# A change to a kernel

A Trainium2 kernel in Tile. Each change is traced through the code before it is run; then its result is given, and at the end why.

## The inputs

The reference program's inputs, by name, type and shape:

~~~text
x: float32 [2, 128, 256, 256]
L0_conv_W_qkv: float32 [384, 128]
L0_conv_W_out: float32 [128, 128]
L0_conv_rel_height: float32 [23, 32]
L0_conv_rel_width: float32 [23, 32]
L1_conv_w1: float32 [128, 128, 5, 1]
L1_conv_w3: float32 [128, 1, 3, 1]
L1_conv_w4: float32 [128, 3, 1, 8]
~~~

## The kernel

This version passes the check below. Parts that the changes do not touch are left out, as marked.

~~~python
from contextlib import ExitStack
import numpy as np
import concourse.bass as bass
import concourse.tile as tile
from concourse import mybir
from concourse._compat import with_exitstack
F32 = mybir.dt.float32
I32 = mybir.dt.int32
AF = mybir.ActivationFunctionType
ALU = mybir.AluOpType
AX = mybir.AxisListType
PSUM = bass.MemoryType.PSUM
DRAM = bass.MemoryType.DRAM
PE = mybir.EngineType.PE
P = 128
W = 256
HEADS = 4
DH = 32
NREL = 23
SCALE = DH ** -0.5
NEG = -1.0e30
NPAIR = 16
XC = 131
XW = 272
DEN_LOW, DEN_HIGH = 1.0e-24, 1.0e36
def host_constants():
    ident = np.eye(P, dtype=np.float32)
    gavg = np.zeros((P, P), np.float32)
    for g in range(P // 4):
        gavg[4 * g : 4 * g + 4, 4 * g : 4 * g + 4] = 0.25
    kb = np.zeros((HEADS, 32, 6, 10), np.float32)
    for c in range(10):
        kb[:, c, :, c] = 1.0
# ... lines 34 to 36 left out
    kb[:, 17, :, :4] = NEG
    flag = np.zeros((2, 4 * NPAIR * 4, 2, 4), np.float32)
    flag[0, :, 0] = 1.0
    flag[1, :, 1] = 1.0
    hot = np.zeros((HEADS, 32, 64), np.float32)
    for key in range(64):
        j, i = divmod(key, 6)
        if key < 60:
            if j < 6:
# ... lines 46 to 48 left out
            hot[:, 12 + i, key] = 1.0
        hot[:, 18, key] = 0.0 if j < 6 else NEG
        hot[:, 19, key] = 0.0 if 4 <= j < 10 else NEG
    keep = np.zeros((HEADS, 32, 2, 2), np.float32)
    for e in range(2):
        keep[:, 6 * e : 6 * e + 6, e, 0] = 1.0
# ... lines 55 to 57 left out
    for ch in range(P):
        sel[:, ch % 8, ch] = 1.0
    return {
        "c_ident": ident,
        "c_sel": sel.reshape(P, P),
        "c_gavg": gavg,
        "c_kb": kb.reshape(P, 60),
        "c_flag": flag.reshape(2, 4 * NPAIR, 32),
        "c_hot": hot.reshape(P, 64),
        "c_keep": keep.reshape(P, 4),
    }
class Norms:
    def __init__(self, nc, glob, small, gavg, ns):
        self.nc, self.glob, self.small, self.gavg, self.ns = nc, glob, small, gavg, ns
    def new(self, name, tag):
        return self.glob.tile([P, self.ns * 4, 6], F32, tag=tag, name=name)
    def chunk(self, st, n, t):
        for c in range(t.shape[1] // 2):
            self.nc.vector.bn_stats(
                st[:, n + c, :], t[:, 2 * c : 2 * c + 2, :].rearrange("p a w -> p (a w)")
            )
    def group(self, st, ps_pool, name):
        nc, glob, small, gavg = self.nc, self.glob, self.small, self.gavg
        mv = small.tile([P, 2], F32, tag="mv", name=f"mv_{name}")
        nc.vector.bn_aggr(mv, st.rearrange("p n k -> p (n k)"))
        pm = ps_pool.tile([P, 512], F32, tag="pj", name=f"pm_{name}")
        nc.tensor.matmul(pm[:, 0:1], gavg, mv[:, 0:1], start=True, stop=True)
        mean = glob.tile([P, 1], F32, tag=f"mean_{name}", name=f"mean_{name}")
        nc.vector.tensor_copy(mean, pm[:, 0:1])
        d = small.tile([P, 1], F32, tag="d", name=f"d_{name}")
        nc.vector.tensor_sub(d, mv[:, 0:1], mean)
        q = small.tile([P, 1], F32, tag="q", name=f"q_{name}")
        nc.vector.tensor_mul(q, d, d)
        nc.vector.tensor_add(q, q, mv[:, 1:2])
        pv = ps_pool.tile([P, 512], F32, tag="pj", name=f"pv_{name}")
        nc.tensor.matmul(pv[:, 0:1], gavg, q, start=True, stop=True)
        v = small.tile([P, 1], F32, tag="v", name=f"v_{name}")
        nc.vector.tensor_scalar(v, pv[:, 0:1], 1e-5, None, ALU.add)
        sd = small.tile([P, 1], F32, tag="sd", name=f"sd_{name}")
        nc.scalar.activation(sd, v, AF.Sqrt)
        r0 = small.tile([P, 1], F32, tag="r0", name=f"r0_{name}")
# ... lines 99 to 102 left out
        rstd = glob.tile([P, 1], F32, tag=f"rstd_{name}", name=f"rstd_{name}")
        nc.vector.reciprocal(rstd, r0)
        return mean, rstd
def attention_fast(tc, io, x1_d, norm, st_x, st_y, tags, ends):
    nc = tc.nc
    x = io["x"]
    NB, _, H, _ = x.shape
    NS = H // 8
    NU = 2 * NB * NS
    with ExitStack() as l0:
        cst = l0.enter_context(tc.tile_pool(name="f_cst", bufs=1))
        ps_pj = l0.enter_context(tc.tile_pool(name="f_pj", bufs=4, space=PSUM))
        ps_s = l0.enter_context(tc.tile_pool(name="f_s", bufs=1, space=PSUM))
        def cload(name, src, shape):
            t = cst.tile(shape, F32, tag=f"f_{name}", name=f"f_{name}")
            nc.sync.dma_start(t, src)
            return t
        wqkvT = cload("wqkvT", io["w_qkvT"], [P, 3 * P])
        woT = cload("woT", io["w_outT"], [P, P])
        hot = cload("hot", io["c_hot"], [P, 64])
        keep = cload("keep", io["c_keep"], [P, 4])
        wq_s = cst.tile([P, P], F32, tag="f_wq_s", name="f_wq_s")
        nc.scalar.mul(wq_s, wqkvT[:, 0:P], SCALE)
        wkT = wqkvT[:, P : 2 * P]
        wvT = wqkvT[:, 2 * P : 3 * P]
        xn = [cst.tile([P, 2, 2, XC, 6], F32, tag=f"f_xn{i}", name=f"f_xn{i}") for i in range(2)]
        kt = [
            [cst.tile([P, 2, XC, 6], F32, tag=f"f_kt{r}{i}", name=f"f_kt{r}{i}") for i in range(2)]
            for r in range(2)
        ]
        vt = cst.tile([P, NPAIR, HEADS, 2, 33], F32, tag="f_vt", name="f_vt")
        sc = [ps_s.tile([P, 512], F32, tag=f"s{h}", name=f"f_s{h}") for h in range(HEADS)]
        xq = cst.tile([P, 4, 4, 4, 2 * NPAIR], F32, tag="f_xq", name="f_xq")
        wb = cst.tile([P, 4, 4, HEADS, 32], F32, tag="f_wb", name="f_wb")
        for i in range(2):
            nc.gpsimd.memset(xn[i], 0.0)
            for r in range(2):
                nc.gpsimd.memset(kt[r][i], 0.0)
        nc.gpsimd.memset(vt, 0.0)
        for c in range(2):
            nc.gpsimd.memset(vt[64 * c : 64 * c + 64, :, :, c, 32:33], 1.0)
        nc.gpsimd.memset(wb, 0.0)
        with ExitStack() as setup:
            sp = setup.enter_context(tc.tile_pool(name="f_setup", bufs=6))
            wq_nat = sp.tile([P, P], F32, tag="wq_nat", name="f_wq_nat", bufs=1)
            nc.sync.dma_start(wq_nat, io["w_q"])
            relT = sp.tile([P, 2 * NREL], F32, tag="relT", name="f_relT", bufs=1)
            nc.sync.dma_start(relT, io["relT"])
            g_rel = sp.tile([P, HEADS, 2 * NREL], F32, tag="g_rel", name="f_g_rel", bufs=1)
            for h in range(HEADS):
                pg = ps_pj.tile([P, 512], F32, tag="pj", name=f"f_pg_{h}")
                nc.tensor.matmul(
                    pg[:, : 2 * NREL], wq_nat[32 * h : 32 * h + 32, :],
                    relT[32 * h : 32 * h + 32, :], start=True, stop=True,
                )
                nc.scalar.mul(g_rel[:, h, :], pg[:, : 2 * NREL], SCALE)
            for t in range(4):
                o = 11 - 2 * t
                nc.scalar.copy(wb[:, t, 0, :, 0:6], g_rel[:, :, o : o + 11 : 2])
                nc.scalar.copy(wb[:, t, 0, :, 6:12], g_rel[:, :, o : o + 11 : 2])
                for t1 in range(1, 4):
                    nc.scalar.copy(wb[:, t, t1, :, 0:12], wb[:, t, 0, :, 0:12])
                o = NREL + 11 - 2 * t
                for t2 in range(4):
                    nc.scalar.copy(wb[:, t2, t, :, 12:18], g_rel[:, :, o : o + 11 : 2])
            for s in range(NS):
                t = sp.tile([P, 8, W], F32, tag="sx", name=f"f_sx_0_{s}")
                nc.sync.dma_start(t, x[0, :, 8 * s : 8 * s + 8, :])
                norm.chunk(st_x[0], 4 * s, t)
        rawp = l0.enter_context(tc.tile_pool(name="f_raw", bufs=4))
        x1p = l0.enter_context(tc.tile_pool(name="f_x1", bufs=2))
        wk = l0.enter_context(tc.tile_pool(name="f_wk", bufs=2))
        raws, norms, qs, cfs, pts, ots, rcs = ({} for _ in range(7))
        def stats_chunk(b, c):
            t = rawp.tile([P, 4, W], F32, tag="sx", name=f"f_sx_{b}_{c}", bufs=2)
            nc.sync.dma_start(t, x[b, :, 4 * c : 4 * c + 4, :])
            norm.chunk(st_x[b], 2 * c, t)
        def load_rows(k):
            b, s = divmod(k, NS)
            t = rawp.tile([P, 10, W], F32, tag="raw", name=f"f_raw_{k}")
            n = min(10, H - 8 * s)
            nc.sync.dma_start(t[:, 0:n, :], x[b, :, 8 * s : 8 * s + n, :])
            raws[k] = t
        def normalise(k):
            b, s = divmod(k, NS)
            if s == 0:
                norms[b] = norm.group(st_x[b], ps_pj, f"x{b}")
                st_y[b] = norm.new(f"st_y{b}", tags[(2 * b + 2) % 3])
                if b + 1 < NB:
                    st_x[b + 1] = norm.new(f"st_x{b + 1}", tags[(2 * b + 1) % 3])
            mean, rstd = norms[b]
            cur, prev = xn[k % 2], xn[(k + 1) % 2]
            cells = cur.rearrange("p r c j i -> p (r c) j i")
            if s == 0:
                nc.gpsimd.memset(cells[:, :, :, 0:1], 0.0)
                lo = 0
            else:
                nc.gpsimd.tensor_copy(
                    cells[:, :, :, 0:2], prev.rearrange("p r c j i -> p (r c) j i")[:, :, :, 4:6]
                )
                lo = 1
            hi = min(10, H - 8 * s) // 2
            rows = raws[k].rearrange("p (i r) (j c) -> p c r j i", r=2, c=2)
            for c in range(2):
                nc.vector.tensor_scalar(
                    cur[:, :, c, 1:129, 1 + lo : 1 + hi], rows[:, c, :, :, lo:hi], mean, rstd,
                    ALU.subtract, ALU.mult,
                )
            if hi < 5:
                nc.gpsimd.memset(cells[:, :, :, 1 + hi : 6], 0.0)
            by_place = cells[:, :, 1:129, 1:5].rearrange("p a (m b) i -> p b i a m", b=4)
            for t2 in range(4):
                nc.gpsimd.tensor_copy(xq[:, t2], by_place[:, t2])
        def keys(u):
            k, r = divmod(u, 2)
            s = k % NS
            cur, prev, xt = kt[r][k % 2], kt[r][(k + 1) % 2], xn[k % 2]
            def part(c, lo, hi):
                n = hi - lo
                pk = ps_pj.tile([P, 512], F32, tag="pj", name=f"f_pk_{u}_{c}_{lo}")
                nc.tensor.matmul(
                    pk[:, : n * P], wkT, xt[:, r, c, 1:129, lo:hi], start=True, stop=True
                )
                nc.scalar.copy(
                    cur[:, c, 1:129, lo:hi], pk[:, : n * P].rearrange("p (j i) -> p j i", i=n)
                )
            if s > 0:
                nc.gpsimd.tensor_copy(cur[:, :, :, 0:2], prev[:, :, :, 4:6])
            parts = [(c, 0, 2) for c in range(2)] if s == 0 else []
            return [lambda p=p: part(*p) for p in parts + [(c, 2, 6) for c in range(2)]]
        def queries(u):
            k, r = divmod(u, 2)
            q = wk.tile([P, 2, 512], F32, tag="q", name=f"f_q_{u}")
            qs[u] = q
            def part(c):
                pq = ps_pj.tile([P, 512], F32, tag="pj", name=f"f_pq_{u}_{c}")
                nc.tensor.matmul(
                    pq, wq_s, xn[k % 2][:, r, c, 1:129, 1:5], start=True, stop=True
                )
                nc.scalar.copy(q[:, c, :], pq)
            return [lambda c=c: part(c) for c in range(2)]
        def coefficients(k, t2):
            if t2 == 0:
                cfs[k] = wk.tile([P, 4, NPAIR, 2, 4, 4], F32, tag="cf", name=f"f_cf_{k}")
            cf = cfs[k].rearrange("p a n e b t -> p e b t (a n)")
            bank = []
            def part(t1):
                if t1 == 0:
                    bank.append(ps_pj.tile([P, 512], F32, tag="pj", name=f"f_pa_{k}_{t2}"))
                pa = bank[0]
                nc.tensor.matmul(
                    pa[:, P * t1 : P * t1 + P], wb[:, t2, t1].rearrange("p h x -> p (h x)"),
                    xq[:, t2, t1].rearrange("p a m -> p (a m)"), start=True, stop=True,
                )
                if t1 == 3:
                    by_e = pa.rearrange("p (t m e) -> p e t m", t=4, e=2)
                    nc.scalar.activation(
                        cf[:, 0, t2], by_e[:, 0], AF.Identity, bias=keep[:, 1:2], scale=keep[:, 0:1]
                    )
                    nc.vector.tensor_scalar(
                        cf[:, 1, t2], by_e[:, 1], keep[:, 2:3], keep[:, 3:4], ALU.mult, ALU.add
                    )
            return [lambda t=t: part(t) for t in range(4)]
        def values(u, j):
            k, r = divmod(u, 2)
            xt = xn[k % 2].rearrange("p r c j i -> p r c (j i)")
            bank = []
            def part(n):
                if n == 0:
                    bank.append(ps_pj.tile([P, 512], F32, tag="pj", name=f"f_pv_{u}_{j}"))
                pv = bank[0]
                for c in range(2):
                    o = 48 * (4 * j + n)
                    nc.tensor.matmul(
                        pv[64 * c : 64 * c + 64, P * n : P * n + P], xt[:, r, c, o : o + 64], wvT,
                        start=True, stop=True,
                    )
                if n == 3:
                    for c in range(2):
                        rows = slice(64 * c, 64 * c + 64)
                        (nc.vector.tensor_copy if c else nc.scalar.copy)(
                            vt[rows, 4 * j : 4 * j + 4, :, c, 0:32],
                            pv[rows].rearrange("p (n h d) -> p n h d", n=4, h=HEADS),
                        )
            return [lambda n=n: part(n) for n in range(4)]
        def biases(u):
            k, r = divmod(u, 2)
            for h in range(HEADS):
                rows = slice(32 * h, 32 * h + 32)
                for c in range(2):
                    nc.tensor.matmul(
                        sc[h][64 * c : 64 * c + 64, :], hot[rows, :],
                        cfs[k].rearrange("p a n e b t -> p a (n e b t)")[rows, 2 * r + c],
                        start=True, stop=False, skip_group_check=True,
                    )
        def scores(u, half):
            k, r = divmod(u, 2)
            keys_k = kt[r][k % 2].rearrange("p c j i -> p c (j i)")
            for n in range(8 * half, 8 * half + 8):
                for h in range(HEADS):
                    rows = slice(32 * h, 32 * h + 32)
                    for c in range(2):
                        nc.tensor.matmul(
                            sc[h][64 * c : 64 * c + 64, 32 * n : 32 * n + 32],
                            keys_k[rows, c, 48 * n : 48 * n + 64], qs[u][rows, c, 32 * n : 32 * n + 32],
                            start=False, stop=n == NPAIR - 1, skip_group_check=True,
                        )
            if half:
                pts[u] = wk.tile([P, HEADS, 512], F32, tag="p", name=f"f_p_{u}", bufs=1)
                for h in range(HEADS):
                    nc.scalar.activation(pts[u][:, h], sc[h], AF.Exp)
        def attend(u):
            p = pts.pop(u)
            on = wk.tile([P, 2, NPAIR, 32], F32, tag="on", name=f"f_on_{u}", bufs=1)
            k, r = divmod(u, 2)
            if r == 0:
                rcs[0] = wk.tile([P, 2, NPAIR, 2, 1], F32, tag="rc", name=f"f_rc_{k}")
            for lo, hi in ((0, 6), (6, 11), (11, NPAIR)):
                bank = ps_pj.tile([P, 512], F32, tag="pj", name=f"f_o_{u}_{lo}")
                po = bank[:, 0 : 66 * (hi - lo)].rearrange("p (n c d) -> p n c d", c=2, d=33)
                for n in range(lo, hi):
                    for h in range(HEADS):
                        nc.tensor.matmul(
                            po[32 * h : 32 * h + 32, n - lo], p[:, h, 32 * n : 32 * n + 32],
                            vt[:, n, h], start=True, stop=True,
                        )
                rc = rcs[0][:, r, lo:hi]
                nc.vector.reciprocal(rc, po[:, :, :, 32:33])
                nc.vector.tensor_tensor(
                    on[:, :, lo:hi].rearrange("p c n d -> p n c d"), po[:, :, :, 0:32],
                    rc.to_broadcast([P, hi - lo, 2, 32]), ALU.mult,
                )
            for c in range(2):
                ot = wk.tile([P, 512], F32, tag=f"ot{c}", name=f"f_ot_{u}_{c}", bufs=1)
                nc.vector.transpose(ot, on[:, c].rearrange("p n d -> p (n d)"))
                ots[u, c] = ot
            if r == 1:
                flat = rcs[0].rearrange("p a b c d -> p (a b c d)")
                ok = wk.tile([P, 4 * NPAIR], F32, tag="ok", name=f"f_ok_{k}")
                nc.vector.tensor_scalar(ok, flat, 1.0 / DEN_HIGH, None, ALU.is_ge)
                nc.vector.scalar_tensor_tensor(ok, flat, 1.0 / DEN_LOW, ok, ALU.is_le, ALU.mult)
                nc.vector.tensor_reduce(ends[:, k : k + 1], ok, AX.X, ALU.min)
        def project(u):
            k, r = divmod(u, 2)
            b, s = divmod(k, NS)
            x1 = x1p.tile([P, 4, W], F32, tag="x1", name=f"f_x1_{u}")
            for c in range(2):
                py = ps_pj.tile([P, 512], F32, tag="pj", name=f"f_py_{u}_{c}")
                nc.tensor.matmul(py, woT, ots.pop((u, c)), start=True, stop=True)
                nc.vector.tensor_tensor(
                    x1[:, :, c:W:2], py.rearrange("p (m t) -> p t m", t=4), raws[k][:, r:8:2, c:W:2],
                    ALU.add,
                )
            nc.gpsimd.dma_start(x1_d[b][s][:, r:8:2, :], x1)
            norm.chunk(st_y[b], 4 * s + 2 * r, x1)
            if r == 1:
                del raws[k]
        def emit(parts):
            for f in parts:
                f()
        load_rows(0)
        load_rows(1)
        with tc.manual_schedule(engines={PE}):
            normalise(0)
            emit(keys(0) + queries(0))
            for t2 in range(4):
                emit(coefficients(0, t2))
            for u in range(NU + 1):
                k, r = divmod(u, 2)
                b, s = divmod(k, NS)
                if u == NU:
                    project(u - 1)
                    break
                more = k + 1 < NB * NS
                if r == 0:
                    if k + 2 < NB * NS:
                        load_rows(k + 2)
                    if more:
                        normalise(k + 1)
                if b + 1 < NB and s + 1 < NS:
                    stats_chunk(b + 1, 2 * s + r)
                    if u < 2:
                        stats_chunk(b + 1, 2 * NS - 2 + u)
                biases(u)
                scores(u, 0)
                for j in range(4):
                    emit(values(u, j))
                scores(u, 1)
                if u + 1 < NU:
                    emit(keys(u + 1))
                if u > 0:
                    project(u - 1)
                attend(u)
                if more:
                    emit(coefficients(k + 1, 2 * r) + coefficients(k + 1, 2 * r + 1))
                if u + 1 < NU:
                    emit(queries(u + 1))
                del qs[u]
def convolutions_fast(tc, io, x1_d, norm, st_y, out):
    nc = tc.nc
    NB, _, H, _ = io["x"].shape
    NS = H // 8
    with ExitStack() as l1:
        cst = l1.enter_context(tc.tile_pool(name="f_l1c", bufs=1))
        rawp = l1.enter_context(tc.tile_pool(name="f_raw1", bufs=4))
        tp = l1.enter_context(tc.tile_pool(name="f_t1", bufs=2))
        wk = l1.enter_context(tc.tile_pool(name="f_wk1", bufs=2))
        ps_pj = l1.enter_context(tc.tile_pool(name="f_ps_pj1", bufs=1, space=PSUM))
        ps_a = l1.enter_context(tc.tile_pool(name="f_ps_a", bufs=2, space=PSUM))
        ps_g = l1.enter_context(tc.tile_pool(name="f_ps_g", bufs=1, space=PSUM))
        ps_b = l1.enter_context(tc.tile_pool(name="f_ps_b", bufs=1, space=PSUM))
        w1 = cst.tile([P, 5, P], F32, tag="w1", name="w1")
        nc.sync.dma_start(w1, io["w1T"])
        w3 = cst.tile([P, 3], F32, tag="w3", name="w3")
        nc.sync.dma_start(w3, io["w3"])
        w4 = cst.tile([P, 3, 32], F32, tag="w4", name="w4")
        nc.sync.dma_start(w4, io["w4g"])
        sel = cst.tile([P, P], F32, tag="sel", name="sel")
        nc.sync.dma_start(sel, io["c_sel"])
        xn = [cst.tile([P, 12, 260], F32, tag=f"xm{i}", name=f"xm{i}") for i in range(2)]
        for i in range(2):
            nc.gpsimd.memset(xn[i], 0.0)
        raws = {}
        def load_rows1(b, s):
            if s == 0:
                pre = rawp.tile([P, 8, W], F32, tag="raw", name=f"raw1_{b}_pre")
                nc.sync.dma_start(pre[:, 5:8, :], x1_d[b][0][:, 0:3, :])
                raws[b, -1] = pre
            t = rawp.tile([P, 8, W], F32, tag="raw", name=f"raw1_{b}_{s}")
            nc.sync.dma_start(t[:, 0:5, :], x1_d[b][s][:, 3:8, :])
            if s + 1 < NS:
                nc.sync.dma_start(t[:, 5:8, :], x1_d[b][s + 1][:, 0:3, :])
            raws[b, s] = t
        def normalise1(b, s, k, mean, rstd):
            cur, prev = xn[k % 2], xn[(k + 1) % 2]
            if s == 0:
                nc.gpsimd.memset(cur[:, 0:1, :], 0.0)
                nc.vector.tensor_scalar(
                    cur[:, 1:4, 2 : 2 + W], raws[b, -1][:, 5:8, :], mean, rstd, ALU.subtract, ALU.mult
                )
            else:
                nc.gpsimd.tensor_copy(cur[:, 0:4, :], prev[:, 8:12, :])
            n = 8 if s + 1 < NS else 5
            nc.vector.tensor_scalar(
                cur[:, 4 : 4 + n, 2 : 2 + W], raws[b, s][:, 0:n, :], mean, rstd, ALU.subtract, ALU.mult
# ... lines 448 to 452 left out
        def start_strip(k):
            b, s = divmod(k, NS)
            if s == 0:
                norms[b] = norm.group(st_y[b], ps_pj, f"y{b}")
            load_rows1(b, s)
            normalise1(b, s, k, *norms[b])
        start_strip(0)
        for k in range(NB * NS):
            b, s = divmod(k, NS)
            xt = xn[k % 2]
            t1 = tp.tile([P, 10, W], F32, tag="t1", name=f"t1_{k}")
            if s == 0:
                nc.gpsimd.memset(t1[:, 0:1, :], 0.0)
                pa = ps_a.tile([P, 512], F32, tag="a", name=f"a_{k}_first")
                for tap in (2, 3, 4):
                    nc.tensor.matmul(
                        pa[:, 0:W], w1[:, tap, :], xt[:, tap - 1, 2 : 2 + W],
                        start=tap == 2, stop=tap == 4,
                    )
                nc.scalar.copy(t1[:, 1, :], pa[:, 0:W])
            else:
                nc.gpsimd.tensor_copy(t1[:, 0:2, :], t1s[k - 1][:, 8:10, :])
            t1s[k] = t1
            if s + 1 == NS:
                nc.gpsimd.memset(t1[:, 9:10, :], 0.0)
            for j in (2, 4, 6, 8):
                n = 1 if j == 8 and s + 1 == NS else 2
                pa = ps_a.tile([P, 512], F32, tag="a", name=f"a_{k}_{j}")
                for tap in range(5):
                    nc.tensor.matmul(
                        pa[:, : n * W], w1[:, tap, :], xt[:, j - 2 + tap : j - 2 + tap + n, 2 : 2 + W],
                        start=tap == 0, stop=tap == 4,
                    )
                nc.scalar.copy(t1[:, j : j + n, :].rearrange("p r w -> p (r w)"), pa[:, : n * W])
            pg = ps_g.tile([P, 512], F32, tag="g", name=f"g_{k}")
            for tap in range(3):
                for j in range(4):
                    nc.tensor.matmul(
                        pg[32 * j : 32 * j + 32, :], w4[:, tap, :],
                        xt[:, 2 * j + 1 : 2 * j + 3, 2 * tap : 2 * tap + W],
                        start=tap == 0, stop=tap == 2,
                    )
            t4 = wk.tile([P, 512], F32, tag="t4", name=f"t4_{k}")
            nc.scalar.copy(t4, pg)
            t3 = wk.tile([P, 8, W], F32, tag="t3", name=f"t3_{k}")
            nc.scalar.activation(t3, t1[:, 0:8, :], AF.Copy, scale=w3[:, 0:1])
# ... lines 499 to 502 left out
            y = wk.tile([P, 8, W], F32, tag="y", name=f"y_{k}")
            for j in range(4):
                pb = ps_b.tile([P, 512], F32, tag=f"b{j}", name=f"b_{k}_{j}")
                nc.tensor.matmul(
                    pb, sel[32 * j : 32 * j + 32, :], t4[32 * j : 32 * j + 32, :], start=True, stop=True
                )
                nc.vector.tensor_tensor(
# ... lines 510 to 515 left out
            del raws[b, s - 1]
            if k + 1 < NB * NS:
                start_strip(k + 1)
def kernel_body(tc, io, out):
    nc = tc.nc
    NB, _, H, _ = io["x"].shape
    NS = H // 8
    with ExitStack() as ctx:
        glob = ctx.enter_context(tc.tile_pool(name="f_glob", bufs=1))
        dram = ctx.enter_context(tc.tile_pool(name="f_dram", bufs=1, space=DRAM))
        small = ctx.enter_context(tc.tile_pool(name="f_small", bufs=4))
        gavg = glob.tile([P, P], F32, tag="f_gavg", name="f_gavg")
        nc.sync.dma_start(gavg, io["c_gavg"])
        x1_d = [
            [dram.tile([P, 8, W], F32, tag=f"f_x1_{b}_{s}", name=f"f_x1_{b}_{s}") for s in range(NS)]
            for b in range(NB)
        ]
        norm = Norms(nc, glob, small, gavg, NS)
        tags = ("f_st0", "f_st1", "f_st2")
        st_x, st_y = {0: norm.new("f_st_x0", tags[0])}, {}
        ends = glob.tile([P, NB * NS], F32, tag="f_ends", name="f_ends")
        attention_fast(tc, io, x1_d, norm, st_x, st_y, tags, ends)
        good = in_range(tc, glob, ends)
        convolutions_fast(tc, io, x1_d, norm, st_y, out)
        count = nc.values_load(good, min_val=0, max_val=P)
    with tc.If(count < P):
        tile_halo_attention_then_conv(tc, io, out)
def in_range(tc, glob, ends):
    nc = tc.nc
    with ExitStack() as ctx:
        sp = ctx.enter_context(tc.tile_pool(name="f_range", bufs=1))
        ps = ctx.enter_context(tc.tile_pool(name="f_range_ps", bufs=1, space=PSUM))
        both = sp.tile([P, 1], F32, tag="both", name="both")
        nc.vector.tensor_reduce(both, ends, AX.X, ALU.min)
        ones = sp.tile([P, 1], F32, tag="ones", name="ones")
        nc.vector.memset(ones, 1.0)
        total = ps.tile([P, 512], F32, tag="total", name="total")
        nc.tensor.matmul(total[0:1, 0:1], both, ones, start=True, stop=True)
        good = glob.tile([1, 1], I32, tag="good", name="good")
        nc.vector.tensor_copy(good, total[0:1, 0:1])
    return good
@with_exitstack
def tile_halo_attention_then_conv(ctx: ExitStack, tc: tile.TileContext, io, out):
    nc = tc.nc
    x = io["x"]
    NB, _, H, _ = x.shape
    NS = H // 8
    glob = ctx.enter_context(tc.tile_pool(name="glob", bufs=1))
    dram = ctx.enter_context(tc.tile_pool(name="dram", bufs=1, space=DRAM))
    small = ctx.enter_context(tc.tile_pool(name="small", bufs=4))
    def load(name, src, shape):
        t = glob.tile(shape, F32, tag=name, name=name)
        nc.sync.dma_start(t, src)
        return t
    ident = load("ident", io["c_ident"], [P, P])
    gavg = load("gavg", io["c_gavg"], [P, P])
    x1_d = [
        [dram.tile([P, 8, W], F32, tag=f"x1_{b}_{s}", name=f"x1_{b}_{s}") for s in range(NS)]
        for b in range(NB)
    ]
    def new_stats(name, tag):
        return glob.tile([P, NS * 4, 6], F32, tag=tag, name=name)
    def chunk_stats(st, n, t):
        for c in range(t.shape[1] // 2):
            nc.vector.bn_stats(st[:, n + c, :], t[:, 2 * c : 2 * c + 2, :].rearrange("p a w -> p (a w)"))
    def group_norm(st, ps_pool, name):
        mv = small.tile([P, 2], F32, tag="mv", name=f"mv_{name}")
        nc.vector.bn_aggr(mv, st.rearrange("p n k -> p (n k)"))
        pm = ps_pool.tile([P, 512], F32, tag="pj", name=f"pm_{name}")
        nc.tensor.matmul(pm[:, 0:1], gavg, mv[:, 0:1], start=True, stop=True)
        mean = glob.tile([P, 1], F32, tag=f"mean_{name}", name=f"mean_{name}")
        nc.vector.tensor_copy(mean, pm[:, 0:1])
        d = small.tile([P, 1], F32, tag="d", name=f"d_{name}")
        nc.vector.tensor_sub(d, mv[:, 0:1], mean)
        q = small.tile([P, 1], F32, tag="q", name=f"q_{name}")
        nc.vector.tensor_mul(q, d, d)
        nc.vector.tensor_add(q, q, mv[:, 1:2])
        pv = ps_pool.tile([P, 512], F32, tag="pj", name=f"pv_{name}")
        nc.tensor.matmul(pv[:, 0:1], gavg, q, start=True, stop=True)
        v = small.tile([P, 1], F32, tag="v", name=f"v_{name}")
        nc.vector.tensor_scalar(v, pv[:, 0:1], 1e-5, None, ALU.add)
        sd = small.tile([P, 1], F32, tag="sd", name=f"sd_{name}")
        nc.scalar.activation(sd, v, AF.Sqrt)
        r0 = small.tile([P, 1], F32, tag="r0", name=f"r0_{name}")
# ... lines 600 to 603 left out
        rstd = glob.tile([P, 1], F32, tag=f"rstd_{name}", name=f"rstd_{name}")
        nc.vector.reciprocal(rstd, r0)
        return mean, rstd
    st_x, st_y = {0: new_stats("st_x0", "st0")}, {}
    with ExitStack() as l0:
        cst = l0.enter_context(tc.tile_pool(name="l0c", bufs=1))
        ps_pj = l0.enter_context(tc.tile_pool(name="ps_pj", bufs=3, space=PSUM))
        ps_s = l0.enter_context(tc.tile_pool(name="ps_s", bufs=2, space=PSUM))
        ps_t = l0.enter_context(tc.tile_pool(name="ps_t", bufs=1, space=PSUM))
        ps_o = l0.enter_context(tc.tile_pool(name="ps_o", bufs=1, space=PSUM))
        def cload(name, src, shape):
            t = cst.tile(shape, F32, tag=name, name=name)
            nc.sync.dma_start(t, src)
            return t
        wqkvT = cload("wqkvT", io["w_qkvT"], [P, 3 * P])
        woT = cload("woT", io["w_outT"], [P, P])
        kb = cload("kb", io["c_kb"], [P, 60])
        wq_s = cst.tile([P, P], F32, tag="wq_s", name="wq_s")
        nc.scalar.mul(wq_s, wqkvT[:, 0:P], SCALE)
        wkT = wqkvT[:, P : 2 * P]
        wvT = wqkvT[:, 2 * P : 3 * P]
        wb = cst.tile([P, 4, 8, HEADS, 32], F32, tag="wb", name="wb")
        xn = [cst.tile([P, 12, XW], F32, tag=f"xn{i}", name=f"xn{i}") for i in range(2)]
        kt = [cst.tile([P, 4, 6, 130], F32, tag=f"kt{i}", name=f"kt{i}") for i in range(2)]
        qbd = [cst.tile([P, NPAIR, HEADS, 4, 8], F32, tag=f"qbd{i}", name=f"qbd{i}") for i in range(2)]
        abd = cst.tile([P, 4, NPAIR, HEADS, 4, 8], F32, tag="abd", name="abd")
        xu = [cst.tile([P, NPAIR, 6, 10], F32, tag=f"xu{i}", name=f"xu{i}") for i in range(2)]
        pt = [cst.tile([P, 8, 64], F32, tag=f"pt{i}", name=f"pt{i}") for i in range(3)]
        vt = [cst.tile([P, 4, HEADS, 33], F32, tag=f"vt{i}", name=f"vt{i}") for i in range(3)]
# ... lines 633 to 644 left out
        setup = ctx.enter_context(ExitStack())
        sp = setup.enter_context(tc.tile_pool(name="setup", bufs=1))
        wq_nat = sp.tile([P, P], F32, tag="wq_nat", name="wq_nat")
        nc.sync.dma_start(wq_nat, io["w_q"])
        relT = sp.tile([P, 2 * NREL], F32, tag="relT", name="relT")
        nc.sync.dma_start(relT, io["relT"])
        g_rel = sp.tile([P, HEADS, 2 * NREL], F32, tag="g_rel", name="g_rel")
        for h in range(HEADS):
            pg = ps_pj.tile([P, 512], F32, tag="pj", name=f"pg_{h}")
# ... lines 654 to 668 left out
        for s in range(NS):
            t = sp.tile([P, 8, W], F32, tag="sx", name=f"sx_0_{s}", bufs=6)
# ... lines 671 to 673 left out
        rawp = l0.enter_context(tc.tile_pool(name="raw", bufs=3))
        x1p = l0.enter_context(tc.tile_pool(name="x1", bufs=3))
        wk = l0.enter_context(tc.tile_pool(name="wk", bufs=2))
        def stats_chunk(b, c):
            t = rawp.tile([P, 4, W], F32, tag="sx", name=f"sx_{b}_{c}", bufs=2)
            nc.sync.dma_start(t, x[b, :, 4 * c : 4 * c + 4, :])
            chunk_stats(st_x[b], 2 * c, t)
        raws = {}
        def load_rows(b, s):
            if s == 0:
                pre = rawp.tile([P, 2, W], F32, tag="pre", name=f"raw_{b}_pre", bufs=1)
                nc.sync.dma_start(pre, x[b, :, 0:2, :])
                raws[b, -1] = pre
            t = rawp.tile([P, 8, W], F32, tag="raw", name=f"raw_{b}_{s}")
            n = min(8, H - 8 * s - 2)
            nc.sync.dma_start(t[:, 0:n, :], x[b, :, 8 * s + 2 : 8 * s + 2 + n, :])
            raws[b, s] = t
        def normalise(b, s, k, mean, rstd):
            cur, prev = xn[k % 2], xn[(k + 1) % 2]
            if s == 0:
                nc.gpsimd.memset(cur[:, 0:2, :], 0.0)
                nc.vector.tensor_scalar(
                    cur[:, 2:4, 2 : 2 + W], raws[b, -1], mean, rstd, ALU.subtract, ALU.mult
                )
            else:
                nc.gpsimd.tensor_copy(cur[:, 0:4, 0:260], prev[:, 8:12, 0:260])
            n = min(8, H - 8 * s - 2)
            nc.vector.tensor_scalar(
                cur[:, 4 : 4 + n, 2 : 2 + W], raws[b, s][:, 0:n, :], mean, rstd, ALU.subtract, ALU.mult
            )
            if n < 8:
                nc.gpsimd.memset(cur[:, 4 + n : 12, :], 0.0)
        def keys(b, s, k):
            cur, prev = kt[k % 2], kt[(k + 1) % 2]
            xt = xn[k % 2]
            if s > 0:
                nc.gpsimd.tensor_copy(cur[:, :, 0:2, :], prev[:, :, 4:6, :])
            for ab in range(4):
                r, c = ab // 2, ab % 2
                for lo, hi in ((0, 2), (2, 6)) if s == 0 else ((2, 6),):
                    n = hi - lo
                    pk = ps_pj.tile([P, 512], F32, tag="pj", name=f"pk_{k}_{ab}_{lo}")
                    nc.tensor.matmul(
                        pk[:, : n * P], wkT, xt[:, 2 * lo + r : 2 * hi : 2, 2 + c : 2 + W : 2],
                        start=True, stop=True,
                    )
                    nc.scalar.copy(
                        cur[:, ab, lo:hi, 1:129], pk[:, : n * P].rearrange("p (r c) -> p r c", c=P)
                    )
        def unfold(k, ab):
            r, c = ab // 2, ab % 2
            xv = xn[k % 2].rearrange("p r (k c) -> p k r c", c=16)
            nc.gpsimd.tensor_copy(xu[ab % 2][:, :, :, 0:8], xv[:, 0:NPAIR, r : r + 11 : 2, c : c + 15 : 2])
            nc.gpsimd.tensor_copy(xu[ab % 2][:, :, :, 8:10], xv[:, 1 : NPAIR + 1, r : r + 11 : 2, c : c + 3 : 2])
        def biases(k):
            xv = xn[k % 2].rearrange("p r (k c) -> p r c k", c=16)
            for t1 in range(4):
                pa = ps_pj.tile([P, 512], F32, tag="pj", name=f"pa_{k}_{t1}")
                for v in range(8):
                    col = 2 + 8 * (v // 4) + 2 * (v % 4)
                    c, k0 = col % 16, col // 16
                    nc.tensor.matmul(
                        pa[:, 64 * v : 64 * v + 64],
                        wb[:, t1, v].rearrange("p h r -> p (h r)"),
                        xv[:, 2 + 2 * t1 : 4 + 2 * t1, c : c + 2, k0 : k0 + NPAIR],
                        start=True, stop=True,
                    )
                for h in range(HEADS):
                    nc.scalar.copy(
                        abd[32 * h : 32 * h + 16, :, :, h, t1, :].rearrange("p k n v -> p (k n) v"),
                        pa[32 * h : 32 * h + 16, :].rearrange("p (v m) -> p m v", v=8),
                    )
        def queries(k, ab):
            r, c = ab // 2, ab % 2
            pq = ps_pj.tile([P, 512], F32, tag="pj", name=f"pq_{k}_{ab}")
            nc.tensor.matmul(
                pq, wq_s, xn[k % 2][:, 2 + r : 10 : 2, 2 + c : 2 + W : 2], start=True, stop=True
            )
            for h in range(HEADS):
                nc.scalar.copy(
                    qbd[ab % 2][32 * h : 32 * h + 32, :, h].rearrange("p n t v -> p t n v"),
                    pq[32 * h : 32 * h + 32, :].rearrange("p (t n v) -> p t n v", t=4, v=8),
                )
        def values(i):
            k, g = divmod(i, 8)
            ab, half = divmod(g, 2)
            pv = ps_pj.tile([P, 512], F32, tag="pj", name=f"pv_{i}")
            for j in range(8):
                r0 = 64 * (j % 2)
                nc.tensor.matmul(
                    pv[r0 : r0 + 60, P * (j // 2) : P * (j // 2) + P],
                    xu[ab % 2][:, 8 * half + j].rearrange("p r c -> p (r c)"), wvT, start=True, stop=True,
                )
            for r0 in (0, 64):
                (nc.vector.tensor_copy if r0 else nc.scalar.copy)(
                    vt[i % 3][r0 : r0 + 60, :, :, 0:32],
                    pv[r0 : r0 + 60, :].rearrange("p (j h d) -> p j h d", j=4, h=HEADS),
                )
        def scores(i):
            k, g = divmod(i, 8)
            ab, half = divmod(g, 2)
            ps = ps_s.tile([P, 8, 64], F32, tag="s", name=f"s_{i}")
            for j in range(8):
                c0 = 8 * (8 * half + j)
                dst = ps[:, j, 0:60]
                nc.tensor.matmul(
                    dst, qbd[ab % 2][:, 8 * half + j].rearrange("p h t v -> p (h t v)"),
                    kt[k % 2][:, ab, :, c0 : c0 + 10], start=True, stop=False,
                )
                nc.tensor.matmul(
                    dst, abd[:, ab, 8 * half + j].rearrange("p h t v -> p (h t v)"), kb,
                    start=False, stop=True,
                )
            mx = wk.tile([P, 8, 1], F32, tag="mx", name=f"mx_{i}")
            nc.vector.tensor_reduce(mx, ps[:, :, 0:60], AX.X, ALU.max)
            p = pt[i % 3]
            nc.vector.tensor_tensor(p[:, :, 0:60], ps[:, :, 0:60], mx.to_broadcast([P, 8, 60]), ALU.subtract)
            nc.scalar.activation(p[:, :, 0:60], p[:, :, 0:60], AF.Exp)
        pts = {}
        def transposes(i):
            p = pt[i % 3]
            pp = ps_t.tile([P, 4, P], F32, tag="t", name=f"t_{i}")
            for j in range(4):
                nc.tensor.transpose(pp[:, j, :], p[:, 2 * j : 2 * j + 2, :].rearrange("p a b -> p (a b)"), ident)
            t = wk.tile([P, 4, P], F32, tag="ptT", name=f"ptT_{i}")
            if i % 2:
                nc.scalar.copy(t, pp)
            else:
                nc.vector.tensor_copy(t, pp)
            pts[i] = t
        po = {}
        def attend(i):
            half = i % 2
            if half == 0:
                for par in range(2):
                    po[par] = ps_o.tile([P, 8, 33], F32, tag=f"o{par}", name=f"o_{i}_{par}")
            t = pts.pop(i)
            v = vt[i % 3]
            for j in range(4):
                for par in range(2):
                    r0 = 64 * par
                    for h in range(HEADS):
                        nc.tensor.matmul(
                            po[par][32 * h : 32 * h + 32, 4 * half + j, :],
                            t[r0 : r0 + 60, j, 32 * h : 32 * h + 32],
                            v[r0 : r0 + 60, j, h, :],
                            start=True, stop=True,
                        )
        ots = {}
        def head_outputs(i):
            on = wk.tile([P, 8, 2, 32], F32, tag="on", name=f"on_{i}", bufs=1)
            for par in range(2):
                rc = wk.tile([P, 8, 1], F32, tag="rc", name=f"rc_{i}_{par}")
                nc.vector.reciprocal(rc, po[par][:, :, 32:33])
                nc.vector.tensor_tensor(
                    on[:, :, par, :], po[par][:, :, 0:32], rc.to_broadcast([P, 8, 32]), ALU.mult
                )
            ot = wk.tile([P, 512], F32, tag="ot", name=f"ot_{i}")
            nc.vector.transpose(ot, on.rearrange("p a b d -> p (a b d)"))
            ots[i] = ot
        x1s = {}
        def project(i, b, s):
            k, g = divmod(i, 8)
            ab = g // 2
            r, c = ab // 2, ab % 2
            if c == 0:
                x1s[0] = x1p.tile([P, 4, W], F32, tag="x1", name=f"x1_{k}_{r}")
            x1 = x1s[0]
            ot = ots.pop(i)
            py = ps_pj.tile([P, 512], F32, tag="pj", name=f"py_{i}")
            nc.tensor.matmul(
                py, woT, ot.rearrange("p (n t q) -> p t n q", n=NPAIR, t=4), start=True, stop=True
            )
            pr = py.rearrange("p (t c) -> p t c", t=4)
            above = raws[b, s - 1] if s == 0 else raws[b, s - 1][:, 6:8, :]
            nc.vector.tensor_tensor(x1[:, 0, c:W:2], pr[:, 0, :], above[:, r, c:W:2], ALU.add)
            nc.vector.tensor_tensor(
                x1[:, 1:4, c:W:2], pr[:, 1:4, :], raws[b, s][:, r:6:2, c:W:2], ALU.add
            )
            if c == 1:
                nc.gpsimd.dma_start(x1_d[b][s][:, r:8:2, :], x1)
                chunk_stats(st_y[b], 4 * s + 2 * r, x1)
            if ab == 3:
                del raws[b, s - 1]
        norms = {}
        def prepare(k):
            b, s = divmod(k, NS)
            if s == 0:
                norms[b] = group_norm(st_x[b], ps_pj, f"x{b}")
                st_y[b] = new_stats(f"st_y{b}", f"st{(2 * b + 2) % 3}")
                if b + 1 < NB:
                    st_x[b + 1] = new_stats(f"st_x{b + 1}", f"st{(2 * b + 1) % 3}")
            normalise(b, s, k, *norms[b])
            keys(b, s, k)
# ... lines 868 to 898 left out
    with ExitStack() as l1:
        cst = l1.enter_context(tc.tile_pool(name="l1c", bufs=1))
        rawp = l1.enter_context(tc.tile_pool(name="raw1", bufs=4))
        tp = l1.enter_context(tc.tile_pool(name="t1", bufs=2))
        wk = l1.enter_context(tc.tile_pool(name="wk1", bufs=2))
        ps_pj = l1.enter_context(tc.tile_pool(name="ps_pj1", bufs=1, space=PSUM))
        ps_a = l1.enter_context(tc.tile_pool(name="ps_a", bufs=3, space=PSUM))
        ps_b = l1.enter_context(tc.tile_pool(name="ps_b", bufs=3, space=PSUM))
        w1 = cst.tile([P, 5, P], F32, tag="w1", name="w1")
        nc.sync.dma_start(w1, io["w1T"])
        w3 = cst.tile([P, 3], F32, tag="w3", name="w3")
        nc.sync.dma_start(w3, io["w3"])
        w4 = cst.tile([P, 3, P], F32, tag="w4", name="w4")
        nc.sync.dma_start(w4, io["w4"])
        xn = [cst.tile([P, 12, 260], F32, tag=f"xm{i}", name=f"xm{i}") for i in range(2)]
# ... lines 914 to 916 left out
        def load_rows1(b, s):
            if s == 0:
                pre = rawp.tile([P, 8, W], F32, tag="raw", name=f"raw1_{b}_pre")
                nc.sync.dma_start(pre[:, 5:8, :], x1_d[b][0][:, 0:3, :])
                raws[b, -1] = pre
            t = rawp.tile([P, 8, W], F32, tag="raw", name=f"raw1_{b}_{s}")
            nc.sync.dma_start(t[:, 0:5, :], x1_d[b][s][:, 3:8, :])
            if s + 1 < NS:
                nc.sync.dma_start(t[:, 5:8, :], x1_d[b][s + 1][:, 0:3, :])
            raws[b, s] = t
# ... lines 927 to 943 left out
        def start_strip(k):
            b, s = divmod(k, NS)
            if s == 0:
                norms[b] = group_norm(st_y[b], ps_pj, f"y{b}")
            load_rows1(b, s)
            normalise1(b, s, k, *norms[b])
        start_strip(0)
        for k in range(NB * NS):
            b, s = divmod(k, NS)
            xt = xn[k % 2]
            t1 = tp.tile([P, 10, W], F32, tag="t1", name=f"t1_{k}")
            if s == 0:
                nc.gpsimd.memset(t1[:, 0:1, :], 0.0)
                pa = ps_a.tile([P, 512], F32, tag="a", name=f"a_{k}_first")
# ... lines 958 to 968 left out
            for j in (2, 4, 6, 8):
                n = 1 if j == 8 and s + 1 == NS else 2
                pa = ps_a.tile([P, 512], F32, tag="a", name=f"a_{k}_{j}")
# ... lines 972 to 977 left out
            t3 = wk.tile([P, 8, W], F32, tag="t3", name=f"t3_{k}")
# ... lines 979 to 983 left out
            y = wk.tile([P, 8, W], F32, tag="y", name=f"y_{k}")
            for j in range(0, 8, 2):
                pb = ps_b.tile([P, 512], F32, tag="b", name=f"b_{k}_{j}")
# ... lines 987 to 1001 left out
def lay_out(inputs):
# ... lines 1003 to 1008 left out
    return {
# ... lines 1010 to 1013 left out
        "relT": c(np.tile(rel, (HEADS, 1))),
        "w1T": c(np.asarray(inputs["L1_conv_w1"])[:, :, :, 0].transpose(1, 2, 0)),
        "w3": c(np.asarray(inputs["L1_conv_w3"])[:, 0, :, 0]),
        "w4": c(np.tile(w4, (1, 1, P // w4.shape[-1]))),
# ... lines 1018 to 1020 left out
def kernel(**inputs):
# ... lines 1022 to 1025 left out
    io = {
        n: nc.dram_tensor(f"in_{n}", a.shape, mybir.dt.from_np(a.dtype), kind="ExternalInput").ap()
        for n, a in arrays.items()
    }
    out = nc.dram_tensor("out", arrays["x"].shape, F32, kind="ExternalOutput").ap()
# ... lines 1031 to 1035 left out
~~~

## The check

Each version is built for the chip and then run in the instruction-level simulator with its race detector on. The run must end, and the outputs must be finite and agree with the reference within bounds. A version can fail by a data race, a semaphore race, a deadlock, NaN or inf, wrong values, a read of memory that it has not written, or a refusal by the build. The simulator fills memory that was never written with NaN and refuses most reads of bytes that still belong to an earlier tile. Tile gives a tile its slot at its first write; tiles of one tag take their slots in the order in which the code first writes them, while other ready work may be reordered; a deadlock over slots is found when the kernel is built.

## Change 1, to the kernel above

~~~diff
--- before.py
+++ after.py
@@ -103,7 +103,7 @@
         rstd = glob.tile([P, 1], F32, tag=f"rstd_{name}", name=f"rstd_{name}")
         nc.vector.reciprocal(rstd, r0)
         return mean, rstd
-def attention_fast(tc, io, x1_d, norm, st_x, st_y, tags, ends):
+def attention_fast(tc, io, x1_d, norm, st_x, st_y, tags, ends, dram):
     nc = tc.nc
     x = io["x"]
     NB, _, H, _ = x.shape
@@ -130,7 +130,13 @@
             [cst.tile([P, 2, XC, 6], F32, tag=f"f_kt{r}{i}", name=f"f_kt{r}{i}") for i in range(2)]
             for r in range(2)
         ]
-        vt = cst.tile([P, NPAIR, HEADS, 2, 33], F32, tag="f_vt", name="f_vt")
+        vt = cst.tile([P, NPAIR, 2, HEADS, 33], F32, tag="f_vt", name="f_vt")
+        vx = [cst.tile([P, 2, 4, HEADS, 33], F32, tag=f"f_vx{i}", name=f"f_vx{i}") for i in range(2)]
+        vx0 = cst.tile([P, 2, 2, HEADS, 33], F32, tag="f_vtop", name="f_vtop")
+        v_d = [
+            [dram.tile([2, XC, 6, HEADS * 33], F32, tag=f"f_v{r}{i}", name=f"f_v{r}{i}") for i in range(2)]
+            for r in range(2)
+        ]
         sc = [ps_s.tile([P, 512], F32, tag=f"s{h}", name=f"f_s{h}") for h in range(HEADS)]
         xq = cst.tile([P, 4, 4, 4, 2 * NPAIR], F32, tag="f_xq", name="f_xq")
         wb = cst.tile([P, 4, 4, HEADS, 32], F32, tag="f_wb", name="f_wb")
@@ -139,10 +145,21 @@
             for r in range(2):
                 nc.gpsimd.memset(kt[r][i], 0.0)
         nc.gpsimd.memset(vt, 0.0)
-        for c in range(2):
-            nc.gpsimd.memset(vt[64 * c : 64 * c + 64, :, :, c, 32:33], 1.0)
+        for i in range(2):
+            nc.gpsimd.memset(vx[i], 1.0)
+        nc.gpsimd.memset(vx0, 1.0)
         nc.gpsimd.memset(wb, 0.0)
         with ExitStack() as setup:
+            pad = setup.enter_context(tc.tile_pool(name="f_pad", bufs=1)).tile(
+                [6, HEADS, 33], F32, tag="f_pad", name="f_pad"
+            )
+            nc.gpsimd.memset(pad, 0.0)
+            nc.gpsimd.memset(pad[:, :, 32:33], 1.0)
+            for r in range(2):
+                for i in range(2):
+                    for c in range(2):
+                        for j in (0, XC - 2, XC - 1):
+                            nc.sync.dma_start(v_d[r][i][c, j], pad.rearrange("p h d -> p (h d)"))
             sp = setup.enter_context(tc.tile_pool(name="f_setup", bufs=6))
             wq_nat = sp.tile([P, P], F32, tag="wq_nat", name="f_wq_nat", bufs=1)
             nc.sync.dma_start(wq_nat, io["w_q"])
@@ -169,7 +186,7 @@
                 t = sp.tile([P, 8, W], F32, tag="sx", name=f"f_sx_0_{s}")
                 nc.sync.dma_start(t, x[0, :, 8 * s : 8 * s + 8, :])
                 norm.chunk(st_x[0], 4 * s, t)
-        rawp = l0.enter_context(tc.tile_pool(name="f_raw", bufs=4))
+        rawp = l0.enter_context(tc.tile_pool(name="f_raw", bufs=3))
         x1p = l0.enter_context(tc.tile_pool(name="f_x1", bufs=2))
         wk = l0.enter_context(tc.tile_pool(name="f_wk", bufs=2))
         raws, norms, qs, cfs, pts, ots, rcs = ({} for _ in range(7))
@@ -263,28 +280,43 @@
                         cf[:, 1, t2], by_e[:, 1], keep[:, 2:3], keep[:, 3:4], ALU.mult, ALU.add
                     )
             return [lambda t=t: part(t) for t in range(4)]
-        def values(u, j):
+        def values(u):
             k, r = divmod(u, 2)
-            xt = xn[k % 2].rearrange("p r c j i -> p r c (j i)")
-            bank = []
-            def part(n):
-                if n == 0:
-                    bank.append(ps_pj.tile([P, 512], F32, tag="pj", name=f"f_pv_{u}_{j}"))
-                pv = bank[0]
+            s = k % NS
+            parts = [(0, vx0)] if s == 0 else []
+            for lo, t in parts + [(2, vx[u % 2])]:
+                n = 4 if lo else 2
+                banks = [ps_pj.tile([P, 512], F32, tag="pj", name=f"f_pv_{u}_{lo}_{c}") for c in range(2)]
                 for c in range(2):
-                    o = 48 * (4 * j + n)
-                    nc.tensor.matmul(
-                        pv[64 * c : 64 * c + 64, P * n : P * n + P], xt[:, r, c, o : o + 64], wvT,
-                        start=True, stop=True,
-                    )
-                if n == 3:
-                    for c in range(2):
-                        rows = slice(64 * c, 64 * c + 64)
-                        (nc.vector.tensor_copy if c else nc.scalar.copy)(
-                            vt[rows, 4 * j : 4 * j + 4, :, c, 0:32],
-                            pv[rows].rearrange("p (n h d) -> p n h d", n=4, h=HEADS),
+                    for i in range(n):
+                        nc.tensor.matmul(
+                            banks[c][:, P * i : P * i + P], xn[k % 2][:, r, c, 1:129, lo + i], wvT,
+                            start=True, stop=True,
                         )
-            return [lambda n=n: part(n) for n in range(4)]
+                    (nc.scalar.copy if c else nc.vector.tensor_copy)(
+                        t[:, c, :, :, 0:32],
+                        banks[c][:, : n * P].rearrange("p (i h d) -> p i h d", i=n, h=HEADS),
+                    )
+                nc.sync.dma_start(
+                    v_d[r][k % 2][:, 1:129, lo : lo + n].rearrange("c j i x -> j c (i x)"),
+                    t.rearrange("p c i h d -> p c (i h d)"),
+                )
+            if s + 1 < NS:
+                nc.sync.dma_start(
+                    v_d[r][(k + 1) % 2][:, 1:129, 0:2].rearrange("c j i x -> j c (i x)"),
+                    vx[u % 2][:, :, 2:4].rearrange("p c i h d -> p c (i h d)"),
+                )
+        def gather(u):
+            k, r = divmod(u, 2)
+            for c in range(2):
+                flat = v_d[r][k % 2][c].rearrange("j i x -> (j i) x")
+                src = bass.AP(
+                    tensor=flat.tensor, offset=flat.offset,
+                    ap=[[HEADS * 33, 64], [48 * HEADS * 33, NPAIR], [1, HEADS * 33]],
+                )
+                nc.sync.dma_start(
+                    vt[64 * c : 64 * c + 64, :, c].rearrange("p n h d -> p n (h d)"), src
+                )
         def biases(u):
             k, r = divmod(u, 2)
             for h in range(HEADS):
@@ -324,7 +356,7 @@
                     for h in range(HEADS):
                         nc.tensor.matmul(
                             po[32 * h : 32 * h + 32, n - lo], p[:, h, 32 * n : 32 * n + 32],
-                            vt[:, n, h], start=True, stop=True,
+                            vt[:, n, :, h], start=True, stop=True,
                         )
                 rc = rcs[0][:, r, lo:hi]
                 nc.vector.reciprocal(rc, po[:, :, :, 32:33])
@@ -365,6 +397,8 @@
         with tc.manual_schedule(engines={PE}):
             normalise(0)
             emit(keys(0) + queries(0))
+            values(0)
+            gather(0)
             for t2 in range(4):
                 emit(coefficients(0, t2))
             for u in range(NU + 1):
@@ -374,25 +408,26 @@
                     project(u - 1)
                     break
                 more = k + 1 < NB * NS
-                if r == 0:
-                    if k + 2 < NB * NS:
-                        load_rows(k + 2)
-                    if more:
-                        normalise(k + 1)
+                if r == 0 and more:
+                    normalise(k + 1)
+                if r == 1 and k + 2 < NB * NS:
+                    load_rows(k + 2)
                 if b + 1 < NB and s + 1 < NS:
                     stats_chunk(b + 1, 2 * s + r)
                     if u < 2:
                         stats_chunk(b + 1, 2 * NS - 2 + u)
                 biases(u)
                 scores(u, 0)
-                for j in range(4):
-                    emit(values(u, j))
+                if u + 1 < NU:
+                    values(u + 1)
                 scores(u, 1)
                 if u + 1 < NU:
                     emit(keys(u + 1))
                 if u > 0:
                     project(u - 1)
                 attend(u)
+                if u + 1 < NU:
+                    gather(u + 1)
                 if more:
                     emit(coefficients(k + 1, 2 * r) + coefficients(k + 1, 2 * r + 1))
                 if u + 1 < NU:
@@ -534,7 +569,7 @@
         tags = ("f_st0", "f_st1", "f_st2")
         st_x, st_y = {0: norm.new("f_st_x0", tags[0])}, {}
         ends = glob.tile([P, NB * NS], F32, tag="f_ends", name="f_ends")
-        attention_fast(tc, io, x1_d, norm, st_x, st_y, tags, ends)
+        attention_fast(tc, io, x1_d, norm, st_x, st_y, tags, ends, dram)
         good = in_range(tc, glob, ends)
         convolutions_fast(tc, io, x1_d, norm, st_y, out)
         count = nc.values_load(good, min_val=0, max_val=P)
~~~

### Trace

1. The hunks, in order.
 - `attention_fast` gains the parameter `dram`.
 - `vt` becomes `[P, NPAIR, 2, HEADS, 33]`. New in SBUF are `vx[0..1]` `[P,2,4,HEADS,33]` and `vx0` `[P,2,2,HEADS,33]`. New in DRAM are four tiles `v_d[r][i]` `[2, XC, 6, 132]`.
 - The memsets of `vt`'s ones column go; `vx` and `vx0` are set to 1.0.
 - A `pad` tile `[6, HEADS, 33]` is sent to cells j = 0, 129 and 130 of each `v_d`.
 - The `f_raw` pool goes from 4 to 3 buffers.
 - `values` is rewritten (PSUM tag `pj`, then `vx`, then `v_d`), and `gather` (`v_d` to `vt`) is new.
 - `attend` reads `vt[:, n, :, h]`.
 - In the main loop `values(u + 1)` moves before `scores(u, 1)`, `gather(u + 1)` follows `attend(u)`, and `load_rows(k + 2)` moves from r = 0 to r = 1.
 - `kernel_body` passes `dram`.

2. Parameter and pool lifetime. `dram` is opened in `kernel_body`'s `ExitStack` and outlives `attention_fast`. The four tags `f_v{r}{i}` are distinct, and distinct from `f_x1_{b}_{s}`. Closed.

3. Does `vt` mean the same to `attend`? The old form gave `[P,2,33]` from `vt[:, n, h]`; the new `vt[:, n, :, h]` is also `[P,2,33]`, with step 132 on c. The output `po[32h:32h+32, n-lo]` is `[32,2,33]`, so the counts match. Rows 0..63 must hold values and a one for c=0 and zeros for c=1; rows 64..127 the reverse. `gather` writes `vt[64 * c : 64 * c + 64, :, c]` and nothing else, while `nc.gpsimd.memset(vt, 0.0)` supplies the opposite blocks. The removed ones memset is replaced by column 32 inside the gathered 132 elements. Closed, provided that column is one in DRAM.

4. Gather arithmetic. `flat` has 131·6 = 786 cells of 132 elements. Partition p at pair n reads cell 48n + p, the cell the old `xt[:, r, c, o : o + 64]` used with o = 48·n. At n=0 these are cells 0..63; at n=7, 336..399; at n=15, 720..783. The largest is below 786, so no access leaves the tile, and c=1 takes its base from `flat.offset`. The destination is 64 partitions by 16 by 132, partition in dim 0 only. Overlapping source reads are harmless: the Trainium skill's DMA page allows a source to repeat. Each DMA has 64·16 = 1024 runs over 16 engines, far below 65,535.

5. Is every gathered cell written? Columns j=0, 129 and 130 come from `for j in (0, XC - 2, XC - 1)`, for both c, both r and both i, six cells each. Their contents are zeros with a one at index 32, as a zero cell of `xn` gave before. Columns 1..128 for s=0: `vx0` writes cells 0:2 and `vx` writes 2:6. For s>0: cells 0:2 were written by the carry of `values(u-2)`, and 2:6 by `values(u)`. Cell 783 is j=130, i=3, which the padding covers. No unwritten byte remains.

6. Does the carry carry the right rows? `vx[u % 2][:, :, 2:4]` is lo=2 plus 2..3, which is cells 4 and 5. `normalise` copies `prev[..., 4:6]` to `cur[..., 0:2]`. These agree. It goes to `v_d[r][(k + 1) % 2]`, same r. At the last strip `s + 1 < NS` is false, and the next image's s=0 writes 0:2 from `vx0`. On that strip hi=4, so cell 5 of `xn` is zeroed and the value becomes zero, as in the old matmul.

7. The matmul: `xn[k % 2][:, r, c, 1:129, lo + i]` is `[P,128]` with step 6, stationary; `wvT` is moving; the output is 128 cells j by 128 channels in columns P·i. For n=4 that is 512 fp32, exactly one bank. The copy splits it as (i h d) into `t[:, c, :, :, 0:32]`, so index 32 keeps the 1.0 of the memset. The store sends `j c (i x)`: partition p goes to j = 1+p, and i and x merge because i steps 132. PSUM is read by ScalarE and VectorE only, in separate banks. Legal.

8. Main-loop availability. At u=0, `values(1)` uses `xn[0]`, ready since `normalise(0)`. At u=1, `values(2)` uses `xn[1]`, written by `normalise(1)` at u=0. At the middle trip u=2k+1, `values(2k+2)` uses strip k+1, normalised at u=2k. At u=NU-1 the guards skip both `values` and `gather`. `values(0)` and `gather(0)` precede the loop. Is `xn` overwritten early? `normalise(k+1)` at u=2k replaces strip k-1, whose last values read was emitted at u=2k-2. Closed.

9. Hazards on reused storage. `vt` has one copy: `gather(u+1)` stands after the matmuls of `attend(u)`, and `attend(u+1)` stands after the gather. `vx[(u+1)%2]` was last sourced by both DMAs of `values(u-1)`; the next copies must wait for them. `vx0` serves r=0 and r=1 in turn with the same wait. `v_d[r][(k+1)%2]` is written by the carry of strip k after the gather of strip k-1, which was emitted earlier.
 All of these are tile accesses that Tile orders by semaphores. Being on one sync queue would not suffice, since the Trainium skill's DMA page says two DMAs through one engine are not ordered. Does the handmade source escape the tracking? It is built with `tensor=flat.tensor` and `offset=flat.offset`, so it names the same DRAM tile and range; nothing printed drops it from the history. Some uncertainty stays on this access.

10. Three raw slots. `load_rows(0)` and `(1)` come first. At u=1, raw 2 takes the third slot. At u=2, `project(1)` makes the last read of raw 0. At u=3, raw 3 takes that slot. Generally `load_rows(k+2)` at u=2k+1 needs raw k-1, last read by `project(2k-1)` at u=2k. That is earlier in the code, so the slot frees without depending on the load. `normalise(k+1)` at u=2k reads raw k+1, loaded at u=2k-1. No cycle.

11. PSUM slots and PE order. `values` takes two `pj` tiles, four at s=0, of four slots. Each is evacuated by a copy waiting only on earlier DMAs from `vx`. Those wait on earlier gathers, and those on earlier `attend` matmuls. Following u backwards, every wait points earlier in PE order, so no loop forms.

12. Space per partition, for the attention pools: constants 86,416 + 8,448 + 2,112 = 96,976 bytes; raw 30,720 + 8,192; x1 8,192; work 41,984; total 186,064. The net change is 10,560 − 10,240 = +320. Only the small global tiles lie outside, and growth is small. `pad` adds 528 during setup alone, before the larger work pools open.

13. Forecast: no fault is found. The riskiest new access is the handmade overlapping read in `gather`. It is closed by `tensor=flat.tensor, offset=flat.offset`, which ties it to the `v_d` tile that the stores write, and by the pad loop that fills j = 0, 129 and 130. A pass is expected.

Verdict before the run: it passes the check (chance of passing: 77 in 100).

### Result

The version passed the check. It also gave the right result on a Trainium2 chip.

## Why change 1 passed

A near version deadlocked:

~~~text
DeadlockException: Deadlock detected!
Tile f_vx0_159 (needed by I-179, InstMemset from kernel.py::150) is waiting for a slot of tag 'f_vx0' (without tag= or offset=, a tile's tag is its name) of pool 'f_cst' (bufs=1); all of that tag's slots are held by f_vx0_157.
Tile f_raw_4_1732 (needed by I-1733, InstDMACopy from kernel.py::201) is waiting for a slot of tag 'raw' of pool 'f_raw' (bufs=4); all of that tag's slots are held by f_raw_0_470, f_raw_1_472, f_raw_2_582, f_raw_3_1163.
[cut]
~~~

From that version to this one:

~~~diff
--- before.py
+++ after.py
@@ -133,5 +133,5 @@
         vt = cst.tile([P, NPAIR, 2, HEADS, 33], F32, tag="f_vt", name="f_vt")
         vx = [cst.tile([P, 2, 4, HEADS, 33], F32, tag=f"f_vx{i}", name=f"f_vx{i}") for i in range(2)]
-        vx0 = cst.tile([P, 2, 2, HEADS, 33], F32, tag="f_vx0", name="f_vx0")
+        vx0 = cst.tile([P, 2, 2, HEADS, 33], F32, tag="f_vtop", name="f_vtop")
         v_d = [
             [dram.tile([2, XC, 6, HEADS * 33], F32, tag=f"f_v{r}{i}", name=f"f_v{r}{i}") for i in range(2)]
@@ -187,5 +187,5 @@
                 nc.sync.dma_start(t, x[0, :, 8 * s : 8 * s + 8, :])
                 norm.chunk(st_x[0], 4 * s, t)
-        rawp = l0.enter_context(tc.tile_pool(name="f_raw", bufs=4))
+        rawp = l0.enter_context(tc.tile_pool(name="f_raw", bufs=3))
         x1p = l0.enter_context(tc.tile_pool(name="f_x1", bufs=2))
         wk = l0.enter_context(tc.tile_pool(name="f_wk", bufs=2))
@@ -409,9 +409,8 @@
                     break
                 more = k + 1 < NB * NS
-                if r == 0:
-                    if k + 2 < NB * NS:
-                        load_rows(k + 2)
-                    if more:
-                        normalise(k + 1)
+                if r == 0 and more:
+                    normalise(k + 1)
+                if r == 1 and k + 2 < NB * NS:
+                    load_rows(k + 2)
                 if b + 1 < NB and s + 1 < NS:
                     stats_chunk(b + 1, 2 * s + r)
~~~

The easiest place to break is the tag of the new tile `vx0`. `vx` already takes the tags `f_vx0` and `f_vx1` through `tag=f"f_vx{i}"`, in `f_cst`, which has `bufs=1`. The rule comes from the message and the Tile page: tiles of one tag share its `bufs` slots, so here two tiles of one tag cannot live together. `tag="f_vtop"` gives `vx0` its own slot.

The near version wrote `tag="f_vx0"`. Its message says `f_vx0_159`, needed by I-179 (an `InstMemset`), waits for a slot held by `f_vx0_157`. By code order the holder is likely `vx[0]` and the waiter `vx0`, whose memset comes after those of `vx`. `vx[0]` is used on every even `u`, so it is released only after its late stores. Yet `gather(0)` needs the store from `vx0`, `attend(0)` needs that gather, and in the code's PE order the matmuls of `values(2)`, which fill `vx[0]` again, stand after `attend(0)`; that closes the cycle.

The line on `f_raw_4_1732` is likely a consequence. With four slots and loads at r == 0, raw 4 would take raw 0's slot, last read by `project(1)` at u=2, before the load at u=4. The passing kernel before the change has that same raw arrangement. The raw edits alone were not run.

The build found the deadlock, so no program of the near version reached a chip.

The trace in hindsight. The forecast was right, but no step decided the real risk: step 2 compared only the DRAM tags `f_v{r}{i}` with `f_x1_{b}_{s}` and never tested `vx0`'s tag against `vx`'s. Step 11 is false in "waiting only on earlier DMAs from vx": each copy also waits on its own matmuls, and the first copy into each of `vx[0]`, `vx[1]` and `vx0` follows that tile's memset, the kind of instruction that stuck in the near version. Recounting step 4's last cell 783 of 786, step 10's slots and step 12's 186,064 bytes found no error. The pass settles step 9's open doubt about the handmade read for the simulator, and the separate chip run gave the right result.

To carry over. When a change adds a long-lived tile to a `bufs=1` pool, expand every formatted tag in that pool and check that the new tag equals none of them, since Tile shares slots by tag even when the Python variables differ.
